# A change to a kernel

A Trainium2 kernel in raw Bass. Each change is traced through the code before it is run; then its result is given, and at the end why.

## The inputs

From the reference program:

~~~python
kernel_name = 'mk_xattn_seq_d2_seqx_r2_52de28'
~~~

The reference program's inputs, by name, type and shape:

~~~text
x: float32 [8, 512, 512]
ctx_1024: float32 [8, 512, 512]
fside_Bx1xSxS2_0: float32 [8, 1, 512, 512]
mask_Bx1x1xS2_ik0: int32 [8, 1, 1, 512]
mask_1x1xSxS_ik0: int32 [1, 1, 512, 512]
L0_xattn_w_q: float32 [512, 1024]
L0_xattn_w_k: float32 [512, 1024]
L0_xattn_w_v: float32 [512, 1024]
L0_xattn_w_o: float32 [1024, 512]
L0_xattn_ln_g: float32 [512]
L0_xattn_ln_b: float32 [512]
L1_xattn_sa_wq: float32 [512, 512]
L1_xattn_sa_bq: float32 [512]
L1_xattn_sa_wk: float32 [512, 512]
L1_xattn_sa_bk: float32 [512]
L1_xattn_sa_wv: float32 [512, 512]
L1_xattn_sa_bv: float32 [512]
L1_xattn_sa_wo: float32 [512, 512]
L1_xattn_sa_bo: float32 [512]
L1_xattn_ca_wq: float32 [512, 512]
L1_xattn_ca_bq: float32 [512]
L1_xattn_ca_wk: float32 [512, 512]
L1_xattn_ca_bk: float32 [512]
L1_xattn_ca_wv: float32 [512, 512]
L1_xattn_ca_bv: float32 [512]
L1_xattn_ca_wo: float32 [512, 512]
L1_xattn_ca_bo: float32 [512]
L1_xattn_ff_w1: float32 [2048, 512]
L1_xattn_ff_b1: float32 [2048]
L1_xattn_ff_w2: float32 [512, 2048]
L1_xattn_ff_b2: float32 [512]
L1_xattn_ln1_g: float32 [512]
L1_xattn_ln1_b: float32 [512]
L1_xattn_ln2_g: float32 [512]
L1_xattn_ln2_b: float32 [512]
L1_xattn_ln3_g: float32 [512]
L1_xattn_ln3_b: float32 [512]
~~~

## The kernel

This version passes the check below. Parts that the changes do not touch are left out, as marked.

~~~python
from contextlib import ExitStack, contextmanager
B, S, D, FF = 8, 512, 512, 2048
P = 128
NT = S // P
KT = D // P
NF = FF // P
AD = 512
NG = AD // P
COL = {"SA": 0, "CA": 12, "FF": 24, "ZERO": 40}
NCOL = 40
CONSTS = 4
ROW = {"L0": 0, "SA": 1, "CA": 2, "FF": 3}
class Stage:
    def __init__(self, name, dk, block, src, res, dst, context, bias, norm, eps, rows, cols):
        self.name, self.dk, self.block = name, dk, block
        self.src, self.res, self.dst = src, res, dst
        self.context, self.bias, self.norm, self.eps = context, bias, norm, eps
        self.rows, self.cols = rows, cols
        self.heads = AD // dk
        self.per_group = P // dk
        self.steps = self.heads * NT
        self.scale = float(dk) ** -0.5
STAGES = [
    Stage("L0a", 64, 0, "x", "x", "half", True, "side", False, 0.0, None, "ZERO"),
    Stage("L0b", 64, 4, "x", "half", "x1", True, "side", True, 1e-6, "L0", "ZERO"),
    Stage("SA", 32, 8, "x1", "x1", "x2", False, "mask", True, 1e-5, "SA", "SA"),
    Stage("CA", 32, 12, "x2", "x2", "x3", True, None, True, 1e-5, "CA", "CA"),
# ... lines 28 to 40 stand in the diff
    "SIDE",
    "MAX",
    "PV",
    "HEAD_LO",
    "X_HI",
    "GROUP_HI",
    "GROUP_LO",
# ... lines 48 to 51 left out
    "RES",
    "STATS",
    "VAR",
    "NORM",
# ... lines 56 to 61 stand in the diff
def timetable(st):
    T, NH = st.steps, st.heads
    wide = st.dk == 64
    ev = []
    def add(slot, step, what=0):
        ev.append((slot, step, what))
    def job(name, slots, later=0):
        for part, slot in enumerate(slots):
            add(slot, "JOB", (name, part))
        if name[0] != "OUT":
            add(slots[-1] + 1 + later, "J_HI", name)
            add(slots[-1] + 2 + later, "J_LO", name)
    for s in range(T):
# ... lines 75 to 92 stand in the diff
    span = T // NG
    for g in range(NG):
        at = span * (g - 1) + (0 if wide else 8)
        job(("Q", g), [at, at, at + 1, at + 1])
        k_at = at + (1 if wide else 2)
        job(("K", g), [k_at, k_at, k_at + 1, k_at + 1])
    if wide:
# ... lines 100 to 108 left out
    for tt in range(NT):
# ... lines 110 to 119 left out
        step = 1 if wide else 2
# ... lines 121 to 136 left out
    return sorted(ev, key=lambda e: (e[0], STEPS.index(e[1])))
def body_steps(st, prev, nxt):
    T = st.steps
    ev = []
    for slot, step, what in timetable(st):
# ... lines 142 to 149 left out
class Tally:
    def __init__(self, sem, unit=1, credit=0):
        self.sem, self.unit, self.credit = sem, unit, credit
        self.n, self.per, self.turn, self.marks = 0, 0, None, {}
    def next(self):
        self.n += 1
        return self.n - 1
    def mark(self, name):
        self.marks[name] = self.n - 1
    def marked(self, name):
        return self.marks.get(name)
    def done(self, n):
        v = self.unit * (n + 1) + self.credit
        return v if self.turn is None else self.turn * (self.per * self.unit) + v
class RingTally(Tally):
    def __init__(self, sems, unit=16, credit=0):
        Tally.__init__(self, None, unit, credit)
        self.sems = sems
    def slot(self, n):
        return n % len(self.sems)
    def sem_of(self, n):
        return self.sems[n % len(self.sems)]
    def done(self, n):
        R = len(self.sems)
        v = self.unit * (n // R + 1) + self.credit
        return v if self.turn is None else self.turn * (self.per // R * self.unit) + v
# ... lines 176 to 184 left out
        t.turn = None
        t.n += per * (count - 1)
        t.marks = {k: v + per * (count - 1) for k, v in t.marks.items()}
def build(nc, x, ctx_t, side, key_mask, pair_mask, w, rows, cols, out):
# ... lines 189 to 192 left out
    BIG = 3.0e38
# ... lines 194 to 197 left out
    with ExitStack() as stack:
        def sb(name, shape, dt=F32):
            return stack.enter_context(nc.sbuf_tensor(name, shape, dt))
        def sem(name):
            return stack.enter_context(nc.semaphore(name))
        W = sb("W", [P, 8, KT, D], F32R)
        R = sb("R", [P, 8, KT, D], F32R)
        cT = R[:, 0:2]
        VAL = R[:, 2:4].rearrange("p a k n -> p (a k n)").rearrange("p (k n) -> p k n", k=NT)
        PT = [R[:, 4 + 2 * i:6 + 2 * i] for i in range(2)]
        xT = sb("xT", [P, 2, KT, S], F32R)
        RAW = sb("RAW", [P, 8, D])
        xs, cs = RAW[:, 0:2], RAW[:, 2:4]
        FB = RAW[:, 4:8]
# ... lines 212 to 225 stand in the diff
        VE = sb("VE", [P, NT])
        RD = sb("RD", [P, NT])
        CONST = sb("CONST", [P, 3])
        EPS = {1e-6: 1, 1e-5: 2}
        HF = PR
        HH, HL = QK[:, :], QS.rearrange("p r c n -> p (r c) n")[:, 0:4]
        psS = stack.enter_context(nc.psum_tensor("psS", [P, 2, 512], F32))
        psT = stack.enter_context(nc.psum_tensor("psT", [P, 3, 512], F32))
        psJ = stack.enter_context(nc.psum_tensor("psJ", [P, 2, 512], F32))
        psV = stack.enter_context(nc.psum_tensor("psV", [P, 512], F32))
        xs_full = [sem(f"xs_full{i}") for i in range(2)]
        ws_full = [sem(f"ws_full{i}") for i in range(8)]
        cs_full = [sem(f"cs_full{i}") for i in range(2)]
# ... lines 239 to 246 left out
        x_hi = sem("x_hi")
        w_hi = sem("w_hi")
        w_lo = sem("w_lo")
        cs_hi = sem("cs_hi")
        cs_lo = sem("cs_lo")
        s_full = sem("s_full")
# ... lines 253 to 259 stand in the diff
        t_evac = sem("t_evac")
        pv_full = sem("pv_full")
        pv_half = sem("pv_half")
        pv_evac = sem("pv_evac")
        o_hi = sem("o_hi")
        o_lo = sem("o_lo")
        j_full = sem("j_full")
        j_hi = sem("j_hi")
        j_evac = sem("j_evac")
        mask_ready = sem("mask_ready")
        side_ready = sem("side_ready")
        res_ready = sem("res_ready")
        mv_ready = sem("mv_ready")
        var_eps = sem("var_eps")
        rstd = sem("rstd")
# ... lines 275 to 287 left out
        qs_zero = sem("qs_zero")
        def w_part(b, part):
            return (W if b < 4 else R)[:, 2 * (b % 4) + part]
        def f32(ap):
# ... lines 292 to 303 stand in the diff
            half, pair, n = name[1], name[2], st.heads // 2
            v = VAL[:, 2 * pair:2 * pair + 2].rearrange("p t (h c) -> p t h c", c=2 * st.dk)
            return v[:, :, half * n:(half + 1) * n, part * st.dk:(part + 1) * st.dk]
        def projected(st, n):
            return psJ[:, n % 2].rearrange("p (t h c) -> p t h c", t=2, c=st.dk)
# ... lines 309 to 311 left out
        def stage_loop(eng, tal, st, names, run, before_drain=lambda st: None):
            per = counts(st)
            names = names + (["cs", "cs_hi", "cs_lo"] if st.context else [])
            names = names + (["mask", "mask_ready", "side", "side_ready"] if st.bias == "side" else [])
            names = names + (["mv", "var", "rstd", "gain", "y_sum", "y_done"] if st.norm else [])
            names = names + (["res"] if st.cols != "ZERO" else [])
            run(prologue(st), 0)
            run(body_steps(st, False, True), 0)
            with turns(eng, B - 2, [(tal[k], per[k]) for k in dict.fromkeys(names) if k in tal]) as r:
                run(body_steps(st, True, True), r + 1)
            run(body_steps(st, True, False), B - 1)
            before_drain(st)
            run(drain(st), B - 1)
        block = stack.enter_context(nc.Block())
        @block.sync
        def _(sp):
            tal = dict(xs=RingTally(xs_full), x_hi=Tally(x_hi, credit=2), cs=RingTally(cs_full),
                       cs_lo=Tally(cs_lo, credit=2), ws=RingTally(ws_full), w_lo=Tally(w_lo, credit=8),
# ... lines 330 to 333 left out
            sp.dma_start(COLS[:, 0:NCOL], cols).then_inc(rows_full, 16)
            def load_x(src, b, tt):
                n = tal["x_hi"].next()
                sp.wait_ge(x_hi, tal["x_hi"].done(n - 2))
                i = tal["xs"].next()
                sp.dma_start(xs[:, tal["xs"].slot(i)], dram[src][b, tt * P:(tt + 1) * P, :]).then_inc(
                    tal["xs"].sem_of(i), 16)
            def load_w(src):
# ... lines 342 to 344 left out
                sp.dma_start(RAW[:, tal["ws"].slot(i)], src).then_inc(tal["ws"].sem_of(i), 16)
            def load_c(st, b, tt):
                n = tal["cs_lo"].next()
                sp.wait_ge(cs_lo, tal["cs_lo"].done(n - 2))
                i = tal["cs"].next()
                sp.dma_start(cs[:, tal["cs"].slot(i)], ctx_t[b, tt * P:(tt + 1) * P, :]).then_inc(
                    tal["cs"].sem_of(i), 16)
            def load_res(res, b, tt):
                i = tal["y"].next()
                sp.wait_ge(y_stored[tt], tal["y"].done(i - NT))
                sp.dma_start(Y[:, tt], dram[res][b, tt * P:(tt + 1) * P, :]).then_inc(y_full[tt], 16)
# ... lines 356 to 362 left out
            def ahead(st):
                sp.wait_ge(x_hi, tal["x_hi"].done(tal["x_hi"].n - 1))
                if st.context:
                    sp.wait_ge(cs_lo, tal["cs_lo"].done(tal["cs_lo"].n - 1))
                sp.wait_ge(s_evac, tal["s"].done(tal["s"].n - 1))
# ... lines 368 to 381 left out
            for st in STAGES:
                new_stage(tal, st)
                begin(st.rows, st.cols != "ZERO", tiles(st.block, 4))
                if st.bias == "mask":
                    for qt in range(NT):
                        i = tal["side"].next()
                        sp.dma_start(FB[:, qt].bitcast(I32), pair_mask[0, 0, qt * P:(qt + 1) * P, :]).then_inc(
                            tal["side"].sem_of(i), 16)
                def run(steps, batch):
                    for step, k, off in steps:
# ... lines 392 to 402 left out
                        elif step == "LOAD_MASK":
                            last = tal["side_ready"].marked(NT - 1)
                            if last is not None:
                                sp.wait_ge(side_ready, tal["side_ready"].done(last))
                            sp.dma_start(ROWS[:, 0].bitcast(I32), key_mask[b, 0, 0:1, :].to_broadcast([P, S])).then_inc(
                                mask_full, 16)
                        elif step == "LOAD_SIDE":
                            i = tal["side"].next()
                            last = tal["s"].marked(st.steps - NT + k)
                            if last is not None:
                                sp.wait_ge(s_evac, tal["s"].done(last))
                            sp.dma_start(FB[:, k], side[b, 0, k * P:(k + 1) * P, :]).then_inc(tal["side"].sem_of(i), 16)
# ... lines 415 to 435 left out
            with turns(sp, B - 2, [(tal[k], NT) for k in ("xs", "x_hi", "y", "y_done")]) as r:
# ... lines 437 to 441 left out
            ff_stores(B - 1)
            for tt in range(NT):
                sp.wait_ge(y_stored[tt], tal["y"].done(tal["y"].n - NT + tt))
# ... lines 445 to 451 stand in the diff
            pe.wait_ge(qs_zero, 1)
            def three(dst, a, b, first=True, last=True):
                nc.tensor.matmul(dst, a[0], b[0], start=first, stop=False)
                nc.tensor.matmul(dst, a[0], b[1], start=False, stop=False)
                return nc.tensor.matmul(dst, a[1], b[0], start=False, stop=last)
            def parts(t, kt, cols):
                return [t[:, p, kt, cols] for p in range(2)]
            def w_parts(b, kt, cols):
                return [w_part(b, p)[:, kt, cols] for p in range(2)]
            def x_turn(tt, psum=psT, ring="t", evac=t_evac, full=t_full):
                i = tal["xs"].next()
                n = tal[ring].next()
                pe.wait_ge(tal["xs"].sem_of(i), tal["xs"].done(i))
                pe.wait_ge(evac, tal[ring].done(n - 2))
                for kt in range(KT):
                    mm = nc.tensor.transpose(psum[:, n % 2, kt * P:(kt + 1) * P],
                                             xs[:, tal["xs"].slot(i), kt * P:(kt + 1) * P], ID[:, :])
                mm.then_inc(full, 1)
            def weights(count):
                for _ in range(count):
                    n = tal["w_lo"].next()
                pe.wait_ge(w_lo, tal["w_lo"].done(n))
            for st in STAGES:
                dk = st.dk
# ... lines 476 to 481 stand in the diff
                    h, qt = divmod(k, NT)
                    n = tal["s"].next()
                    if qt == 0:
                        i = tal["stack"].next()
                        pe.wait_ge(stacked, tal["stack"].done(i))
                    pe.wait_ge(s_evac, tal["s"].done(n - 2))
                    tile = slice(qt * P, (qt + 1) * P)
                    q, kk, k_lo = (QS[:, h % 2, c] for c in range(3))
                    if dk == 64:
                        nc.tensor.matmul(psS[:, n % 2], q[:, tile], kk, start=True, stop=False)
                        mm = nc.tensor.matmul(psS[:, n % 2], q[:, tile], k_lo, start=False, stop=True)
# ... lines 493 to 512 stand in the diff
                        pe.wait_ge(t_evac, tal["t"].done(tal["t"].marked(("turned", NT * h + NT - 1))))
                        pe.wait_ge(pv_evac, tal["pv"].done(n - 1))
                    if h % (st.heads // 2) == 0 and kt % 2 == 0:
                        made = tal["j"].marked(("V", h // (st.heads // 2), kt // 2))
                        pe.wait_ge(j_evac, tal["j"].done(made))
                    for p in range(2):
                        mm = nc.tensor.matmul(psV[0:2 * dk], VAL[:, kt, 2 * dk * h:2 * dk * (h + 1)],
                                              PT[h % 2][:, p, kt, :], start=(kt == 0 and p == 0),
                                              stop=(kt == NT - 1 and p == 1))
                    if kt == NT - 1:
                        mm.then_inc(pv_full, 1)
                def job(name, part):
                    if part == 0:
                        n = tal["j"].next()
                        tal["j"].mark(name)
                        if name == ("Q", 0):
                            pe.wait_ge(j_evac, tal["j"].done(tal["j"].marked(("x", NT - 1))))
                        if name == ("K", 0) and st.context:
                            pe.wait_ge(cs_lo, tal["cs_lo"].done(tal["cs_lo"].marked(NT - 1)))
                        if name == ("OUT", 0):
                            pe.wait_ge(o_lo, tal["o_lo"].done(tal["o_lo"].marked(NG - 1)))
                        pe.wait_ge(j_evac, tal["j"].done(n - 2))
                    n = tal["j"].n - 1
                    kind, last = name[0], part == KT - 1
                    if kind in "QK":
                        cols = slice(name[1] * P, (name[1] + 1) * P)
                        data, b = (xT, 0) if kind == "Q" else (src, 1)
                        mm = three(psJ[:, n % 2], w_parts(b, part, cols), parts(data, part, slice(0, S)), part == 0, last)
                    elif kind == "OUT":
                        tile = slice(name[1] * P, (name[1] + 1) * P)
                        mm = three(psJ[:, n % 2], parts(OT, part, tile), w_parts(3, part, slice(0, D)), part == 0, last)
                    else:
                        half, which = AD // 2, part // 2
                        tile = slice((2 * name[2] + which) * P, (2 * name[2] + which + 1) * P)
                        for kt in (0, 1) if part % 2 == 0 else (2, 3):
                            mm = three(psJ[:, n % 2, which * half:(which + 1) * half], parts(src, kt, tile),
                                       w_parts(2, kt, slice(name[1] * half, (name[1] + 1) * half)), kt == 0, kt == KT - 1)
                    if last:
                        mm.then_inc(j_full, 1)
                def run(steps, batch):
                    for step, k, _ in steps:
                        if step == "SCORE":
# ... lines 555 to 560 stand in the diff
                        elif step == "PV":
                            values(*k)
                        elif step == "JOB":
                            job(*k)
                        elif step == "C_LO":
                            tal["cs_lo"].next()
                            tal["cs_lo"].mark(k)
# ... lines 568 to 574 stand in the diff
            def up(f, x_last):
                n = tal["u"].next()
                if f == 0:
                    pe.wait_ge(t_evac, tal["t"].done(x_last))
                pe.wait_ge(h_full, tal["u"].done(n - 2))
                for kt in range(KT):
                    mm = three(psS[:, n % 2], w_parts(f // 4, kt, slice((f % 4) * P, (f % 4 + 1) * P)),
                               parts(xT, kt, slice(0, S)), kt == 0, kt == KT - 1)
                mm.then_inc(u_full, 1)
            def down(f):
# ... lines 585 to 590 left out
                for tt in range(NT):
                    h = [t[:, n % 4, tt * P:(tt + 1) * P] for t in (HH, HL)]
                    mm = three(acc[tt], h, w_parts(4 + f // 4, f % 4, slice(0, D)), f == 0, f == NF - 1)
                mm.then_inc(h_used, 1)
# ... lines 595 to 605 left out
            for tt in range(NT):
                x_turn(tt)
            with turns(pe, B - 1, [(tal["xs"], NT), (tal["t"], NT), (tal["u"], NF), (tal["h"], NF), (tal["acc"], NT)]):
                ff(tal["t"].n - 1, True)
# ... lines 610 to 616 stand in the diff
            act.sem_inc(h_full, 2)
            act.wait_ge(const_ready, CONSTS)
            act.wait_ge(rows_full, 16)
            def split_hi(dst, src, which, done):
                i = tal[which].next()
                act.wait_ge(tal[which].sem_of(i), tal[which].done(i))
                nc.scalar.activation(dst, src[:, tal[which].slot(i)], ACT.Copy).then_inc(done, 1)
            def x_hi_part(tt, psum=psT, ring="t", full=t_full):
                n = tal[ring].next()
                act.wait_ge(full, tal[ring].done(n))
                nc.scalar.activation(xT[:, 0, :, tt * P:(tt + 1) * P],
                                     psum[:, n % 2].rearrange("p (k t) -> p k t", k=KT), ACT.Copy).then_inc(x_hi, 1)
            for st in STAGES:
                dk = st.dk
                last = tal["j"].marked(("OUT", NT - 1))
                new_stage(tal, st)
                for b in range(4):
                    if b == 3 and last is not None:
                        act.wait_ge(j_full, tal["j"].done(last))
                    for kt in range(KT):
                        split_hi(w_part(b, 0)[:, kt], RAW, "ws", w_hi)
                def projection_hi(name):
# ... lines 639 to 642 left out
                    if kind == "Q" and used is not None:
                        act.wait_ge(stacked, tal["stack"].done(used))
                    act.wait_ge(j_full, tal["j"].done(n))
                    if kind in "QK":
                        col = bias_col(st, kind, g)
                        nc.scalar.activation(QK[:, 2 * "QK".index(kind)], psJ[:, n % 2], ACT.Identity,
                                             bias=COLS[:, col:col + 1]).then_inc(j_hi, 1)
                    else:
                        nc.scalar.activation(value_part(st, name, 0), projected(st, n), ACT.Copy).then_inc(j_hi, 1)
                def head_lo(h):
                    g, j = divmod(h, st.per_group)
                    n = tal["pv"].next()
                    act.wait_ge(pv_full, tal["pv"].done(n))
                    if j == 0:
# ... lines 657 to 682 stand in the diff
                            split_hi(cT[:, 0, k], cs, "cs", cs_hi)
                        elif step == "HEAD_LO":
                            head_lo(k)
                        elif step == "HEAD_SUM":
                            tal["pv_evac"].next()
                        elif step == "GROUP_HI":
                            group_hi(k)
                        elif step == "J_HI":
                            projection_hi(k)
                        elif step == "OUT_SUM":
                            tal["j"].next()
                            tal["j"].mark(("OUT", k))
# ... lines 695 to 701 stand in the diff
                if b == 3:
                    act.wait_ge(j_full, tal["j"].done(last))
                for kt in range(KT):
                    split_hi(w_part(b, 0)[:, kt], RAW, "ws", w_hi)
            def relu(f):
# ... lines 707 to 710 left out
                nc.scalar.activation(HF[:, n % 4], psS[:, n % 2], ACT.Relu,
                                     bias=COLS[:, COL["FF"] + f:COL["FF"] + f + 1]).then_inc(h_full, 1)
# ... lines 713 to 717 left out
                for tt in range(NT):
                    x_hi_part(tt)
            for f in range(NF):
                relu(f)
# ... lines 722 to 728 stand in the diff
                       y_sum=Tally(y_sum), mask_ready=Tally(mask_ready), mv=Tally(mv_ready), gain=Tally(y_gain))
            nc.vector.memset(CONST[:, 0:1], -0.5).then_inc(const_ready, 1)
            nc.vector.memset(CONST[:, 1:2], 1e-6).then_inc(const_ready, 1)
            nc.vector.memset(CONST[:, 2:3], 1e-5).then_inc(const_ready, 1)
            nc.vector.memset(COLS[:, NCOL:NCOL + NG], 0.0).then_inc(const_ready, 1)
            dve.sem_inc(s_evac, 2)
            dve.sem_inc(t_evac, 2)
            dve.sem_inc(pv_evac, 1)
            dve.sem_inc(j_evac, 2)
            dve.sem_inc(o_lo, 1)
            dve.sem_inc(acc_evac, NT)
            dve.sem_inc(w_lo, 8)
            dve.sem_inc(cs_lo, 2)
# ... lines 742 to 744 left out
            def x_lo_part(tt, psum=psT, ring="t", evac=t_evac):
                n = tal[ring].next()
                i = tal["x_hi"].next()
                dve.wait_ge(x_hi, tal["x_hi"].done(i))
                hi, lo = (xT[:, p, :, tt * P:(tt + 1) * P] for p in range(2))
                nc.vector.tensor_tensor(lo, psum[:, n % 2].rearrange("p (k t) -> p k t", k=KT), f32(hi),
                                        ALU.subtract).then_inc(evac, 1)
            def split_lo(dst, hi, src, ring, which, split, done):
                n = tal[which].next()
                dve.wait_ge(split, tal[which].done(n))
                nc.vector.tensor_tensor(dst, src[:, n % ring], f32(hi), ALU.subtract).then_inc(done, 1)
# ... lines 756 to 762 left out
            def normalise(tt):
# ... lines 764 to 767 left out
                nc.vector.scalar_tensor_tensor(out=Y[:, tt], in0=Y[:, tt], scalar=MV[:, tt, 0:1], in1=ROWS[:, 1],
                                               op0=ALU.subtract, op1=ALU.mult).then_inc(y_gain, 1)
                dve.wait_ge(rstd, tal["rstd"].done(n))
                dve.wait_ge(y_gain, tal["gain"].done(i))
                nc.vector.scalar_tensor_tensor(out=Y[:, tt], in0=Y[:, tt], scalar=RD[:, tt:tt + 1], in1=ROWS[:, 2],
                                               op0=ALU.mult, op1=ALU.add).then_inc(y_done, 1)
            rows_seen = 16
            for st in STAGES:
                dk = st.dk
# ... lines 777 to 783 left out
                if st.bias == "mask":
                    for qt in range(NT):
                        i = tal["side"].next()
                        dve.wait_ge(side_full[qt], tal["side"].done(i))
                        nc.vector.tensor_scalar(FB[:, qt], FB[:, qt].bitcast(I32), 0.0, -FILL, ALU.is_equal,
                                                ALU.mult).then_inc(conv_done, 1)
                    dve.wait_ge(conv_done, NT)
                    gate()
                def largest(k):
                    n = tal["s"].next()
                    if st.bias == "side" and k < NT:
                        i = tal["side_ready"].marked(k)
                        dve.wait_ge(side_ready, tal["side_ready"].done(i))
                    dve.wait_ge(s_full, tal["s"].done(n))
# ... lines 798 to 807 stand in the diff
                    tal["j_own"].next()
                    i = tal["j_hi"].next()
                    kind, g = name[0], name[1]
                    dve.wait_ge(j_hi, tal["j_hi"].done(i))
                    if kind in "QK":
                        col, qk = bias_col(st, kind, g), 2 * "QK".index(kind)
                        nc.vector.scalar_tensor_tensor(
                            out=QK[:, qk + 1], in0=psJ[:, n % 2], scalar=COLS[:, col:col + 1], in1=f32(QK[:, qk]),
                            op0=ALU.add, op1=ALU.subtract).then_inc(j_evac, 1)
                    else:
                        nc.vector.tensor_tensor(value_part(st, name, 1), projected(st, n), f32(value_part(st, name, 0)),
                                                ALU.subtract).then_inc(j_evac, 1)
# ... lines 820 to 828 stand in the diff
                    dve.wait_ge(o_hi, tal["o_hi"].done(i))
                    nc.vector.scalar_tensor_tensor(
                        out=OT[:, 1, g], in0=OG[:, :], scalar=COLS[:, col:col + 1], in1=f32(OT[:, 0, g]),
                        op0=ALU.add, op1=ALU.subtract).then_inc(o_lo, 1)
                def out_sum(tt):
                    n = tal["j"].next()
                    tal["j_own"].next()
                    tal["j_own"].mark(tt)
                    i = tal["y"].next()
                    dve.wait_ge(j_full, tal["j"].done(n))
                    if st.cols != "ZERO":
                        m = tal["res"].next()
                        dve.wait_ge(res_ready, tal["res"].done(m))
                    else:
                        dve.wait_ge(y_full[tt], tal["y"].done(i))
                    nc.vector.tensor_tensor(Y[:, tt], psJ[:, n % 2], Y[:, tt], ALU.add).then_inc(j_evac, 1)
                def run(steps, batch):
                    for step, k, _ in steps:
                        if step == "P_LO":
                            h, qt = divmod(k, NT)
                            n = tal["t"].next()
# ... lines 850 to 864 stand in the diff
                            tal["side_ready"].mark(k)
                            dve.wait_ge(side_full[k], tal["side"].done(i))
                            if k == 0:
                                dve.wait_ge(mask_ready, tal["mask_ready"].done(tal["mask_ready"].n - 1))
                            nc.vector.scalar_tensor_tensor(out=FB[:, k], in0=FB[:, k], scalar=1.0 / st.scale, in1=ROWS[:, 0],
                                                           op0=ALU.mult, op1=ALU.add).then_inc(side_ready, 1)
                        elif step == "MAX":
                            largest(k)
                        elif step == "HEAD_SUM":
# ... lines 874 to 884 left out
                        elif step == "NORM":
                            if st.norm:
                                normalise(k)
                            else:
                                dve.wait_ge(j_evac, tal["j_own"].done(tal["j_own"].marked(k)))
                                dve.sem_inc(y_norm, 1)
                        elif step == "ROWMASK":
                            i = tal["mask"].next()
                            tal["mask_ready"].next()
# ... lines 894 to 900 stand in the diff
            for b in range(8):
                for kt in range(KT):
                    split_lo(w_part(b, 1)[:, kt], w_part(b, 0)[:, kt], RAW, 8, "w_hi", w_hi, w_lo)
            rows_seen += 48
            dve.wait_ge(rows_full, rows_seen)
            def hidden(f):
# ... lines 907 to 912 left out
                dve.wait_ge(h_hi, tal["hi"].done(m))
                nc.vector.tensor_tensor(HL[:, n % 4], HF[:, n % 4], f32(HH[:, n % 4]), ALU.subtract).then_inc(h_lo, 1)
            def sums():
                dve.wait_ge(h_used, tal["used"].done(tal["used"].n - 1))
                for tt in range(NT):
# ... lines 918 to 920 left out
                    dve.wait_ge(res_ready, tal["res"].done(m))
# ... lines 922 to 938 left out
            per = dict(x_hi=NT, t=NT, h=NF, used=NF, hi=NF, res=NT, acc_own=NT, rstd=NT, y_sum=NT, mv=NT, gain=NT)
# ... lines 940 to 943 left out
                statistics(tt)
            for tt in range(NT):
                normalise(tt)
# ... lines 947 to 957 stand in the diff
            def issued(which):
                last_op[0] = which
                tal[which].next()
            nc.gpsimd.memset(ID[:, :], 0.0).then_inc(ident_zero, 1)
            pool.wait_ge(ident_zero, 1)
            nc.gpsimd.affine_select(out=ID[:, :], in_=ID[:, :], compare_op=ALU.not_equal, fill=1.0, base=0,
# ... lines 964 to 970 left out
            def residual(tt):
# ... lines 972 to 975 left out
                nc.gpsimd.tensor_tensor(Y[:, tt], Y[:, tt], ROWS[:, 0], ALU.add).then_inc(res_ready, 1)
            def deviation(tt, eps):
# ... lines 978 to 985 left out
                nc.gpsimd.tensor_tensor(RD[:, tt:tt + 1], VE[:, tt:tt + 1], CONST[:, 0:1], ALU.pow).then_inc(rstd, 1)
            rows_seen = 16
            for st in STAGES:
                new_stage(tal, st)
                if st.name == "SA":
                    pool.wait_ge(s_full, tal["s"].done(tal["s"].n - 1))
# ... lines 992 to 997 left out
                def stack_piece(h, piece):
                    if piece == 0:
                        if h % st.per_group == 0:
                            split = tal["j"].marked(("K", h // st.per_group))
                            pool.wait_ge(j_evac, tal["j"].done(split))
                        used = tal["s"].marked((h - 2) % st.heads * NT + NT - 1)
                        if used is not None:
                            pool.wait_ge(s_full, tal["s"].done(used))
# ... lines 1006 to 1008 left out
                    dk, j = st.dk, h % st.per_group
                    src = f32(QK[j * dk:(j + 1) * dk])
                    dst = QS[:, h % 2]
                    pair = [src[:, 0:3:2], src[:, 1:3], src[:, 3] if dk == 64 else src[:, 0:4:3]][piece]
                    to = dst[0:dk, 2] if dk == 64 and piece == 2 else dst[piece * dk:(piece + 1) * dk, 0:2]
                    nc.gpsimd.tensor_scalar(to, pair, 1.0, 1.0, ALU.mult, ALU.mult).then_inc(stacked, 1)
                def run(steps, batch):
                    for step, k, _ in steps:
                        if step == "SCORE":
                            tal["s"].next()
                            tal["s"].mark(k)
                        elif step in ("J_LO", "X_LO", "OUT_SUM"):
                            tal["j"].next()
# ... lines 1022 to 1040 stand in the diff
            pool.wait_ge(rows_full, rows_seen)
            for tt in range(NT):
                residual(tt)
            with turns(pool, B - 1, [(tal[k], NT) for k in ("y", "mv", "var", "res", "rstd")]):
# ... lines 1045 to 1093 left out
~~~

## The check

Each version is built for the chip and then run in the instruction-level simulator with its race detector on. The run must end, and the outputs must be finite and agree with the reference within bounds. A version can fail by a data race, a semaphore race, a deadlock, NaN or inf, wrong values, a read of memory that it has not written, or a refusal by the build. The simulator fills memory that was never written with NaN and refuses most reads of bytes that still belong to an earlier tile.

## Change 1, to the kernel above

~~~diff
--- before.py
+++ after.py
@@ -28,13 +28,16 @@
 ]
 FF_BLOCK, FF_EPS = 16, 1e-5
 STEPS = [
-    "PROB",
     "P_LO",
+    "RECIP",
+    "SPREAD",
     "X_LO",
     "HEAD_SUM",
     "J_LO",
     "OUT_SUM",
+    "SCALE",
     "P_HI",
+    "PASS",
     "EXP",
     "SCORE",
     "X_TURN",
@@ -56,6 +59,7 @@
     "ROWMASK",
     "JOB",
     "TURN",
+    "R_TURN",
     "LOAD_X", "LOAD_C", "LOAD_MASK", "LOAD_SIDE", "LOAD_RES",
     "STORE",
 ]
@@ -75,18 +79,23 @@
         add(s, "SCORE", s)
         add(s, "MAX", s)
         add(s + 1, "EXP", s)
-        add(s + 2, "PROB", s)
-        add(s + 3, "TURN", s)
-        add(s + 4, "P_HI", s)
-        add(s + 5, "P_LO", s)
+        add(s + 2, "TURN", s)
+        add(s + 3, "P_HI", s)
+        add(s + 4, "P_LO", s)
     for h in range(NH):
         for kt in range(NT):
-            add(NT * h + (9, 9, 10, 10)[kt], "PV", (h, kt))
-        add(NT * h + 11, "HEAD_LO", h)
-        add(NT * h + 12, "HEAD_SUM", h)
+            add(NT * h + (8, 8, 9, 9)[kt], "PV", (h, kt))
+        add(NT * h + 10, "HEAD_LO", h)
+        add(NT * h + 11, "HEAD_SUM", h)
         if h % st.per_group == st.per_group - 1:
-            add(NT * h + 13, "GROUP_HI", h // st.per_group)
-            add(NT * h + 14, "GROUP_LO", h // st.per_group)
+            g = h // st.per_group
+            add(NT * h + 5, "RECIP", g)
+            add(NT * h + 6, "SPREAD", g)
+            add(NT * h + 10, "R_TURN", g)
+            add(NT * h + 11, "PASS", g)
+            add(NT * h + 12, "SCALE", g)
+            add(NT * h + 13, "GROUP_HI", g)
+            add(NT * h + 14, "GROUP_LO", g)
         for piece in range(3):
             first = (-4, -3, -2) if wide else (-3, -2, -2)
             add(NT * h + (first[piece] if h % st.per_group == 0 else piece - 5), "STACK", (h, piece))
@@ -212,14 +221,15 @@
         QK = sb("QK", [P, 4, S], F32R)
         QS = sb("QS", [P, 2, 3, S], F32R)
         PR = sb("PR", [P, 4, S])
+        RB = PR[:, 3]
         OT = sb("OT", [P, 2, NG, S], F32R)
         OG = sb("OG", [P, S])
         Y = sb("Y", [P, NT, D])
         ROWS = sb("ROWS", [P, 3, D])
         COLS = sb("COLS", [P, NCOL + NG])
         MN = sb("MN", [P, 8])
-        SM = sb("SM", [P, 8])
-        RS = sb("RS", [P, 8])
+        SM = sb("SM", [P, 2, 4 * NT])
+        RS = sb("RS", [P, 2, 4 * NT])
         ID = sb("ID", [P, P])
         ST = sb("ST", [P, NT, 6])
         MV = sb("MV", [P, NT, 2])
@@ -253,7 +263,7 @@
         s_evac = sem("s_evac")
         exp_done = sem("exp_done")
         recip_done = sem("recip_done")
-        p_ready = sem("p_ready")
+        r_spread = sem("r_spread")
         stacked = sem("stacked")
         t_full = sem("t_full")
         t_hi = sem("t_hi")
@@ -292,12 +302,26 @@
             return ap.bitcast(F32)
         def counts(st):
             T, H = st.steps, st.heads
-            return dict(xs=NT, x_hi=NT, cs=KT, cs_hi=KT, cs_lo=KT, s=T, s_full=T, exp=T, recip=T, p=T, t=T, t_hi=T,
-                        pv=H, pv_half=H, pv_evac=H, o_hi=NG, o_lo=NG, j=2 * NG + 3 * NT, j_own=2 * NG + 3 * NT,
+            return dict(xs=NT, x_hi=NT, cs=KT, cs_hi=KT, cs_lo=KT, s=T, s_full=T, exp=T, recip=NG, spread=NG, t=T + NG, t_hi=T,
+                        pv=H, pv_half=H, pv_own=H, pv_evac=H, t_own=T + NG, o_hi=NG, o_lo=NG, j=2 * NG + 3 * NT, j_own=2 * NG + 3 * NT,
                         j_hi=2 * NG + NT, stack=H, pieces=3 * H, mask=1, mask_ready=1, side=NT, side_ready=NT, res=NT, y=NT, mv=NT,
                         var=NT, rstd=NT, y_norm=NT, gain=NT, y_done=NT, y_sum=NT)
-        def turned(st, k):
-            return psT[:, 1 if k == st.steps - 1 else k % 3]
+        def turned(place):
+            return psT[:, place]
+        def places(st):
+            T = st.steps
+            order = sorted([((k + 2) % T, 0, k) for k in range(T)] +
+                           [((NT * (g + 1) * st.per_group - NT + 10) % T, 1, ("R", g)) for g in range(NG)])
+            return {what: i % 3 for i, (_, _, what) in enumerate(order)}
+        def beside(st):
+            return (7, 15) if st.dk == 64 else (7,)
+        def prob(st, k):
+            if k in beside(st):
+                return PR[:, 3]
+            return PR[:, (k - sum(1 for b in beside(st) if b < k)) % 3]
+        def row_sums(st, t, g):
+            n = st.per_group * NT
+            return t[:, g % 2, 0:n].rearrange("p (t j) -> p t j", j=st.per_group)
         def bias_col(st, which, g):
             return COL[st.cols] + (0 if st.cols == "ZERO" else "QKV".index(which) * NG) + g
         def value_part(st, name, part):
@@ -445,7 +469,7 @@
         @block.tensor
         def _(pe):
             tal = dict(xs=RingTally(xs_full), w_lo=Tally(w_lo, credit=8), cs_lo=Tally(cs_lo, credit=2), s=Tally(s_evac, credit=2),
-                       p=Tally(p_ready), t=Tally(t_evac, credit=2), pv=Tally(pv_evac, credit=1),
+                       exp=Tally(exp_done), spread=Tally(r_spread), t=Tally(t_evac, credit=2), pv=Tally(pv_evac, credit=1),
                        o_lo=Tally(o_lo, credit=1), j=Tally(j_evac, credit=2), stack=Tally(stacked, unit=3))
             pe.sem_inc(h_used, 4)
             pe.wait_ge(ident_ready, 1)
@@ -476,6 +500,8 @@
                 src = cT if st.context else xT
                 new_stage(tal, st)
                 weights(4 * KT)
+                if tal["t"].n:
+                    pe.wait_ge(t_evac, tal["t"].done(tal["t"].n - 1))
                 if st.dk == 32:
                     pe.wait_ge(qs_zero, 2)
                 def score(k):
@@ -493,20 +519,29 @@
                     else:
                         mm = nc.tensor.matmul(psS[:, n % 2], q[:, tile], kk, start=True, stop=True)
                     mm.then_inc(s_full, 1)
-                def turn(k):
-                    n = tal["t"].next()
-                    i = tal["p"].next()
-                    pe.wait_ge(p_ready, tal["p"].done(i))
-                    slot = 1 if k == st.steps - 1 else k % 3
-                    last = tal["t"].marked(("slot", slot))
+                place = places(st)
+                def turn_place(what):
+                    tal["t"].next()
+                    last = tal["t"].marked(("place", place[what]))
                     if last is not None:
                         pe.wait_ge(t_evac, tal["t"].done(last))
-                    tal["t"].mark(("slot", slot))
+                    tal["t"].mark(("place", place[what]))
+                    return turned(place[what])
+                def turn(k):
+                    i = tal["exp"].next()
+                    pe.wait_ge(exp_done, tal["exp"].done(i))
+                    dst = turn_place(k)
                     for kt in range(NT):
-                        mm = nc.tensor.transpose(turned(st, k)[:, kt * P:(kt + 1) * P], PR[:, k % 4, kt * P:(kt + 1) * P],
-                                                 ID[:, :])
+                        mm = nc.tensor.transpose(dst[:, kt * P:(kt + 1) * P], prob(st, k)[:, kt * P:(kt + 1) * P], ID[:, :])
                     mm.then_inc(t_full, 1)
                     tal["t"].mark(("turned", k))
+                def turn_reciprocals(g):
+                    i = tal["spread"].next()
+                    pe.wait_ge(r_spread, tal["spread"].done(i))
+                    dst = turn_place(("R", g))
+                    for tt in range(NT):
+                        mm = nc.tensor.transpose(dst[:, tt * P:(tt + 1) * P], RB[:, tt * P:(tt + 1) * P], ID[:, :])
+                    mm.then_inc(t_full, 1)
                 def values(h, kt):
                     if kt == 0:
                         n = tal["pv"].next()
@@ -555,6 +590,8 @@
                             score(k)
                         elif step == "TURN":
                             turn(k)
+                        elif step == "R_TURN":
+                            turn_reciprocals(k)
                         elif step == "X_TURN":
                             x_turn(k, psJ, "j", j_evac, j_full)
                             tal["j"].mark(("x", k))
@@ -568,7 +605,7 @@
                         elif step == "GROUP_LO":
                             tal["o_lo"].next()
                             tal["o_lo"].mark(k)
-                stage_loop(pe, tal, st, ["xs", "s", "p", "t", "pv", "o_lo", "j", "stack"], run)
+                stage_loop(pe, tal, st, ["xs", "s", "exp", "spread", "t", "pv", "o_lo", "j", "stack"], run)
             tal.update(u=Tally(h_full, credit=2), h=Tally(h_lo, credit=4), acc=Tally(acc_evac, credit=NT))
             weights(8 * KT)
             acc = [psJ[:, 0], psJ[:, 1], psV[:, :], psT[:, 2]]
@@ -610,7 +647,7 @@
             ff(tal["t"].n - 1, False)
         @block.scalar
         def _(act):
-            tal = dict(ws=RingTally(ws_full), cs=RingTally(cs_full), t=Tally(t_full), s=Tally(s_evac, credit=2), pv=Tally(pv_full),
+            tal = dict(ws=RingTally(ws_full), cs=RingTally(cs_full), t=Tally(t_full), t_own=Tally(t_evac, credit=2), s=Tally(s_evac, credit=2), pv=Tally(pv_full),
                        o_lo=Tally(o_lo, credit=1), pv_evac=Tally(pv_evac, credit=1), j=Tally(j_full),
                        stack=Tally(stacked, unit=3))
             act.sem_inc(x_hi, 2)
@@ -657,26 +694,35 @@
                         i = tal["o_lo"].next()
                         act.wait_ge(o_lo, tal["o_lo"].done(i - 1))
                     nc.scalar.activation(OG[j * dk:(j + 1) * dk, :], psV[dk:2 * dk], ACT.Copy).then_inc(pv_half, 1)
+                place = places(st)
                 def group_hi(g):
                     last = tal["j"].marked(("OUT", NT - 1))
                     if g == 0 and last is not None:
                         act.wait_ge(j_full, tal["j"].done(last))
                     col = bias_col(st, "V", g)
-                    act.wait_ge(pv_evac, tal["pv_evac"].done(tal["pv_evac"].n - 1))
+                    act.wait_ge(t_evac, tal["t_own"].done(tal["t_own"].marked(("R", g))))
                     nc.scalar.activation(OT[:, 0, g], OG[:, :], ACT.Identity, bias=COLS[:, col:col + 1]).then_inc(o_hi, 1)
                 def run(steps, batch):
                     for step, k, _ in steps:
                         if step == "EXP":
                             n = tal["s"].next()
                             act.wait_ge(s_evac, tal["s"].done(n))
-                            nc.scalar.activation(PR[:, k % 4], PR[:, k % 4], ACT.Exp, bias=MN[:, k % 8:k % 8 + 1], scale=-1.0,
-                                                 accum_out=SM[:, k % 8:k % 8 + 1]).then_inc(exp_done, 1)
+                            h, qt = divmod(k, NT)
+                            g, j = divmod(h, st.per_group)
+                            nc.scalar.activation(prob(st, k), prob(st, k), ACT.Exp, bias=MN[:, k % 8:k % 8 + 1], scale=-1.0,
+                                                 accum_out=row_sums(st, SM, g)[:, qt, j:j + 1]).then_inc(exp_done, 1)
                         elif step == "P_HI":
                             h, qt = divmod(k, NT)
                             n = tal["t"].next()
+                            tal["t_own"].next()
                             act.wait_ge(t_full, tal["t"].done(n))
                             nc.scalar.activation(PT[h % 2][:, 0, :, qt * P:(qt + 1) * P],
-                                                 turned(st, k).rearrange("p (k t) -> p k t", k=NT), ACT.Copy).then_inc(t_hi, 1)
+                                                 turned(place[k]).rearrange("p (k t) -> p k t", k=NT),
+                                                 ACT.Copy).then_inc(t_hi, 1)
+                        elif step == "PASS":
+                            tal["t"].next()
+                            tal["t_own"].next()
+                            tal["t_own"].mark(("R", k))
                         elif step == "X_HI":
                             x_hi_part(k, psJ, "j", j_full)
                         elif step == "C_HI":
@@ -695,7 +741,7 @@
                         elif step == "STACK" and k[1] == 2:
                             tal["stack"].next()
                             tal["stack"].mark(k[0])
-                stage_loop(act, tal, st, ["t", "s", "pv", "o_lo", "pv_evac", "j", "stack"], run)
+                stage_loop(act, tal, st, ["t", "t_own", "s", "pv", "o_lo", "pv_evac", "j", "stack"], run)
             tal.update(u=Tally(u_full), h=Tally(h_lo, credit=4))
             last = tal["j"].marked(("OUT", NT - 1))
             for b in range(8):
@@ -722,7 +768,7 @@
         @block.vector
         def _(dve):
             tal = dict(x_hi=Tally(x_hi, credit=2), w_hi=Tally(w_hi), cs_hi=Tally(cs_hi), s=Tally(s_full), exp=Tally(exp_done),
-                       t_hi=Tally(t_hi), t=Tally(t_full), pv_half=Tally(pv_half), pv=Tally(pv_full), o_hi=Tally(o_hi),
+                       t_hi=Tally(t_hi), t=Tally(t_full), pv_half=Tally(pv_half), pv_own=Tally(pv_evac, credit=1), o_hi=Tally(o_hi),
                        j=Tally(j_full), j_hi=Tally(j_hi), j_own=Tally(j_evac, credit=2),
                        acc_own=Tally(acc_evac, credit=NT), mask=Tally(mask_full, unit=16), side=RingTally(side_full),
                        side_ready=Tally(side_ready), y=RingTally(y_full), res=Tally(res_ready), rstd=Tally(rstd),
@@ -798,10 +844,10 @@
                     if st.bias:
                         gate()
                         nc.vector.tensor_tensor_reduce(
-                            out=PR[:, k % 4], in0=psS[:, n % 2], in1=FB[:, k % NT], scale=-st.scale, scalar=BIG,
+                            out=prob(st, k), in0=psS[:, n % 2], in1=FB[:, k % NT], scale=-st.scale, scalar=BIG,
                             op0=ALU.add, op1=ALU.min, accum_out=MN[:, k % 8:k % 8 + 1]).then_inc(s_evac, 1)
                     else:
-                        nc.vector.tensor_scalar(PR[:, k % 4], psS[:, n % 2], -st.scale, None, ALU.mult, ALU.min,
+                        nc.vector.tensor_scalar(prob(st, k), psS[:, n % 2], -st.scale, None, ALU.mult, ALU.min,
                                                 accum_out=MN[:, k % 8:k % 8 + 1]).then_inc(s_evac, 1)
                 def projection_lo(name):
                     n = tal["j"].next()
@@ -820,9 +866,20 @@
                 def head_sum(h):
                     j = h % st.per_group
                     n = tal["pv_half"].next()
+                    tal["pv_own"].next()
                     og = OG[j * dk:(j + 1) * dk, :]
                     dve.wait_ge(pv_half, tal["pv_half"].done(n))
                     nc.vector.tensor_tensor(og, psV[0:dk], og, ALU.add).then_inc(pv_evac, 1)
+                place = places(st)
+                def row_reciprocals(g):
+                    i = tal["exp"].marked(NT * ((g + 1) * st.per_group - 1) + NT - 1)
+                    dve.wait_ge(exp_done, tal["exp"].done(i))
+                    nc.vector.reciprocal(row_sums(st, RS, g), row_sums(st, SM, g)).then_inc(recip_done, 1)
+                def scale_group(g):
+                    n = tal["t"].next()
+                    dve.wait_ge(t_full, tal["t"].done(n))
+                    dve.wait_ge(pv_evac, tal["pv_own"].done(tal["pv_own"].n - 1))
+                    nc.vector.tensor_tensor(OG[:, :], turned(place["R", g]), OG[:, :], ALU.mult).then_inc(t_evac, 1)
                 def group_lo(g):
                     i = tal["o_hi"].next()
                     col = bias_col(st, "V", g)
@@ -850,15 +907,18 @@
                             i = tal["t_hi"].next()
                             dve.wait_ge(t_hi, tal["t_hi"].done(i))
                             hi, lo = (PT[h % 2][:, p, :, qt * P:(qt + 1) * P] for p in range(2))
-                            nc.vector.tensor_tensor(lo, turned(st, k).rearrange("p (k t) -> p k t", k=NT), f32(hi),
+                            nc.vector.tensor_tensor(lo, turned(place[k]).rearrange("p (k t) -> p k t", k=NT), f32(hi),
                                                     ALU.subtract).then_inc(t_evac, 1)
                         elif step == "X_LO":
                             tal["j_own"].next()
                             x_lo_part(k, psJ, "j", j_evac)
-                        elif step == "PROB":
-                            n = tal["exp"].next()
-                            dve.wait_ge(exp_done, tal["exp"].done(n))
-                            nc.vector.reciprocal(RS[:, k % 8:k % 8 + 1], SM[:, k % 8:k % 8 + 1]).then_inc(recip_done, 1)
+                        elif step == "EXP":
+                            tal["exp"].next()
+                            tal["exp"].mark(k)
+                        elif step == "RECIP":
+                            row_reciprocals(k)
+                        elif step == "SCALE":
+                            scale_group(k)
                         elif step == "SIDE":
                             i = tal["side"].next()
                             tal["side_ready"].next()
@@ -894,7 +954,7 @@
                             dve.wait_ge(mask_full, tal["mask"].done(i))
                             nc.vector.tensor_scalar(ROWS[:, 0], ROWS[:, 0].bitcast(I32), 0.0, -FILL, ALU.is_equal,
                                                     ALU.mult).then_inc(mask_ready, 1)
-                stage_loop(dve, tal, st, ["x_hi", "s", "exp", "t_hi", "t", "pv_half", "o_hi", "j", "j_hi", "j_own", "y"],
+                stage_loop(dve, tal, st, ["x_hi", "s", "exp", "t_hi", "t", "pv_half", "pv_own", "o_hi", "j", "j_hi", "j_own", "y"],
                            run)
             tal.update(h=Tally(h_full, credit=2), used=Tally(h_used, credit=4), hi=Tally(h_hi))
             acc = [psJ[:, 0], psJ[:, 1], psV[:, :], psT[:, 2]]
@@ -947,11 +1007,11 @@
         @block.gpsimd
         def _(pool):
             tal = dict(recip=Tally(recip_done), y=RingTally(y_full), mv=Tally(mv_ready), var=Tally(var_eps),
-                       j=Tally(j_evac, credit=2), s=Tally(s_full), p=Tally(p_ready), pieces=Tally(stacked),
+                       j=Tally(j_evac, credit=2), s=Tally(s_full), spread=Tally(r_spread), t=Tally(t_full), pieces=Tally(stacked),
                        res=Tally(res_ready), rstd=Tally(rstd))
             last_op = [None]
             def settle(shifts):
-                sems = dict(p=p_ready, pieces=stacked, res=res_ready, rstd=rstd)
+                sems = dict(spread=r_spread, pieces=stacked, res=res_ready, rstd=rstd)
                 if last_op[0] and (shifts or last_op[0] == "pieces"):
                     own = tal[last_op[0]]
                     pool.wait_ge(sems[last_op[0]], own.done(own.n - 1))
@@ -1022,19 +1082,26 @@
                             tal["j"].mark(k)
                         elif step == "STACK":
                             stack_piece(*k)
-                        elif step == "PROB":
+                        elif step in ("TURN", "R_TURN"):
+                            tal["t"].next()
+                            if step == "TURN" and k in beside(st):
+                                tal["t"].mark("beside")
+                        elif step == "SPREAD":
                             n = tal["recip"].next()
                             settle(False)
                             pool.wait_ge(recip_done, tal["recip"].done(n))
+                            if tal["t"].marked("beside") is not None:
+                                pool.wait_ge(t_full, tal["t"].done(tal["t"].marked("beside")))
                             gate()
-                            issued("p")
-                            nc.gpsimd.tensor_scalar(PR[:, k % 4], PR[:, k % 4], RS[:, k % 8:k % 8 + 1], 1.0, ALU.mult,
-                                                    ALU.mult).then_inc(p_ready, 1)
+                            issued("spread")
+                            wide = row_sums(st, RS, k).unsqueeze(3).to_broadcast([P, NT, st.per_group, st.dk])
+                            nc.gpsimd.tensor_scalar(RB[:, :].rearrange("p (t j d) -> p t j d", t=NT, j=st.per_group), wide,
+                                                    1.0, 1.0, ALU.mult, ALU.mult).then_inc(r_spread, 1)
                         elif step == "RES" and st.cols != "ZERO":
                             residual(k)
                         elif step == "VAR" and st.norm:
                             deviation(k, st.eps)
-                stage_loop(pool, tal, st, ["recip", "j", "s", "p", "pieces"] + (["y"] if st.cols != "ZERO" else []), run)
+                stage_loop(pool, tal, st, ["recip", "j", "s", "spread", "t", "pieces"] + (["y"] if st.cols != "ZERO" else []), run)
                 if st.cols == "ZERO":
                     tal["y"].n += B * NT
             rows_seen += 48
~~~

### Trace

1. The diff, in order.
   - STEPS loses PROB and gains RECIP, SPREAD, SCALE, PASS, R_TURN.
   - The timetable moves TURN/P_HI/P_LO, PV, HEAD_LO and HEAD_SUM one slot earlier. Per group it adds RECIP at NT*h+5, SPREAD +6, R_TURN +10, PASS +11 and SCALE +12.
   - `RB = PR[:, 3]`; SM and RS grow to [P,2,16]; `p_ready` becomes `r_spread`.
   - `counts`, `places`, `prob`, `row_sums` are changed or new.
   - PE: TURN waits `exp_done`; `turn_reciprocals` and a stage-start `t_evac` wait are new.
   - ACT: sums go into SM, PASS counts, and GROUP_HI waits `t_evac`.
   - DVE: grouped reciprocals and `scale_group`.
   - Pool: a broadcast into RB replaces the scaling of each PR.

2. Arithmetic. P is no longer normalised. `RB` is viewed as (t j d), with t stride per_group*dk = 128. RB[q, t*128 + j*dk + d] is the reciprocal of head j, query tile t. Transposing each 128-column tile gives [j*dk+d, q], which is OG's layout (`OG[j*dk:(j+1)*dk]`). EXP writes its sum to `row_sums(st, SM, g)[:, qt, j:j+1]`, the same indices. The V bias is added in GROUP_HI after the scaling, so O/sum + bias holds.

3. Does PR rotation survive three places plus one? For dk=64, T=32 and two steps are beside: k=5,6,7,8,9,10 take places 2,0,3,1,2,0. T-2=30 and, for dk=32, T-1=63 both divide by 3, so the wrap is continuous. MAX(k) reuses the place of k-3 or older. TURN(k-3) is issued in slot k-1 and SCORE(k) in slot k. `dve.wait_ge(s_full, ...)` therefore follows the transpose, because the Trainium skill's TensorE page has matmuls complete in program order.

4. RB against PR[3], dk=64. Prob 7 occupies slots 7–9, SPREAD 0 is slot 10 and R_TURN 0 is slot 14. Prob 15 occupies 15–17, SPREAD 1 is 18, R_TURN 1 is 22. SPREAD 2 is 26, R_TURN 2 is 30, SPREAD 3 is 34 and R_TURN 3 is 38, which is slot 6 of the next batch; prob 7 follows at 7. dk=32: SPREAD 18, 34, 50, 66; R_TURN 22, 38, 54, 70 (slot 6). No interval overlaps.

5. What orders them? MAX(7) and MAX(15) wait on a SCORE issued after the preceding R_TURN. SPREAD after a beside TURN has `pool.wait_ge(t_full, ... marked("beside"))`. SPREAD 2 after R_TURN 1 has no direct wait. Its `recip_done` needs exp 23, which needs MAX 23, then SCORE 23 in slot 23, after R_TURN 1 in slot 22. SPREAD 3 goes through SCORE 31 after slot 30. Ordered.

6. SM and RS reuse. Group g+2 starts EXP at slot 8g+17, waiting for MAX at 8g+16, behind RECIP g at 8g+9 on VectorE's strict FIFO. For RS, RECIP g+2 at 8g+25 follows MAXes whose SCOREs come after R_TURN g, which waited `r_spread`. Four groups keep parity over batches.

7. Do the t counters agree? PE: TURN(4h+8) then R_TURN in slot 4h+10, since TURN precedes R_TURN in STEPS. ACT: P_HI(4h+8) then PASS in 4h+11. DVE: P_LO(4h+8) then SCALE in 4h+12. Pool counts TURN and R_TURN as PE does. Every list has T+NG per batch, and each `stage_loop` name list of PE, ACT, DVE and Pool carries `t`; `t_own`, `pv_own` and `spread` are carried too.

8. psT places. For T=32 there are 36 items, 36 % 3 = 0. For T=64 there are 68, 68 % 3 = 2, so a place returns after two items at the wrap: k=60 holds place 0 and k=62 takes place 0. Does it overwrite? `turn_place` waits `t_evac` on the place's own mark. P_LO(60) is the first DVE step of slot 64 and needs only P_HI of slot 63, so TURN(62) in slot 64 neither races nor locks. After R, TURN(4h+11) at slot 4h+13 waits SCALE at 4h+12. The first body lacks R 3, but labels, not counts, pick the place, and the marks at body end match the steady ones.

9. Stage change and FF. The new stage waits all earlier `t_evac`. FF's x_turn begins at an even n (36*16+68*16): psT[0] waits item n-2 and psT[1] waits n-1, which is R 3 in place 1 (index 7). Place 2 was released earlier still. Closed by `pe.wait_ge(evac, tal[ring].done(n - 2))`.

10. OG. HEAD_LO(h+1) and GROUP_LO now share slot 4h+14. Can they lock? ACT's HEAD_LO waits `o_lo`. DVE reaches GROUP_LO after P_LO (P_HI of slot 13) and MAX (SCORE of slot 14), neither behind that HEAD_LO, and `o_hi` came from slot 13. SCALE in slot 12 needs R_TURN from slot 10 and HEAD_SUM from slot 11 through `pv_own`; GROUP_HI in 13 waits the marked `t_evac`. The chain only goes backward.

11. PT and PV. PV(h) at 4h+8 waits P_LO(4h+3) of slot 4h+7. P_HI(4h) of slot 4h+3 follows TURN at 4h+2, behind PV(h-2) at 4h+1. PV(h+1) at 4h+12 waits HEAD_SUM at 4h+11. The V job slots are left out, so whether V is projected by slot 8 rests on unseen lines; the `j_evac` wait is kept, so earlier PV cannot race.

12. Removed waits. PE lost `p_ready` but gained `exp_done`, which orders the in-place exponentials before the transpose. ACT in slot s still waits on a TURN of slot s-1, so writes that leaned on this (C_HI into cT) keep the cover. Pool lost its per-step `recip_done`; `stack_piece` keeps its `j_evac` and `s_full` waits.

13. Operands and space. The Pool op reads RS through a zero-step innermost dimension, partition plus three free dimensions, all in SBUF, with an equal-shaped output. SCALE has one PSUM and one SBUF input, both from partition 0. Space: the large tensors come to 220 KiB = 225280 B, the small ones to 956 B before; +192 B gives 226428 of 229376. A 16 KiB carveout would already have refused the passing kernel, so the limit lies above.

14. Weighing. No fault is found in the printed lines. The riskiest access is SPREAD 2 into RB after R_TURN 1, with no direct wait; a line closing it is `dve.wait_ge(exp_done, tal["exp"].done(i))`, through SCORE 23. What remains uncertain is the hidden V job timing. The forecast is a pass.

Verdict before the run: it passes the check (chance of passing: 82 in 100).

### Result

The version passed the check. It also gave the right result on a Trainium2 chip.

## Why change 1 passed

A near version deadlocked:

~~~text
DeadlockException: Deadlock detected!
simulate(): machine quiescent with 14 timeline(s) still parked — deadlock:
  Core 0: DVE waits for PE, PE waits for DVE.
  The program has branches, so an instruction said to be still to come may never run.
  Core 0: DVE is stuck at I-21054 (EventSemaphore, just before kernel.py:845): s_full (Sem134) is 583 and must be >= 584. PE I-6746 (Matmult, kernel.py:519) adds 1 on each pass of its loop, and PE is stuck in that loop at I-6920; 319 more instructions would add to it.
[cut]
~~~

From that version to this one:

~~~diff
--- before.py
+++ after.py
@@ -310,6 +310,7 @@
             return psT[:, place]
         def places(st):
-            order = sorted([(k + 2, 0, k) for k in range(st.steps)] +
-                           [(NT * (g + 1) * st.per_group - NT + 10, 1, ("R", g)) for g in range(NG)])
+            T = st.steps
+            order = sorted([((k + 2) % T, 0, k) for k in range(T)] +
+                           [((NT * (g + 1) * st.per_group - NT + 10) % T, 1, ("R", g)) for g in range(NG)])
             return {what: i % 3 for i, (_, _, what) in enumerate(order)}
         def beside(st):
~~~

The rule comes from the code. `turn_place` reserves a psT place and waits `t_evac` for that place's last user, so that user's release must not need work queued on PE behind the wait; here `places` secures this by ranking items in the order in which PE issues them, across the batch wrap too. R 3 is issued at slot T+6, which the next batch's body runs as slot 6, just after TURN(4). The near version sorted it last.

With T=64 that gave R 3 index 67, place 1, the place of k=4 (index 4). By the printed `turn_place`, `R_TURN` then waited for P_LO(4), due on DVE in slot 8. DVE first had to pass MAX(7) in slot 7, whose SCORE(7) stood behind that wait on PE.

The message fits. Two stages of 32*8 scores give 512, and 583-512=71=64+7, so `s_full` must reach 584 for k=7 of SA's second batch. At T=32, R 3 had index 35, place 2, last used by k=2, whose P_LO runs in slot 6. That explains why L0a and L0b got through.

The `% T` in `order` ranks the items from k=62 at slot 0. k=4 gets index 6, place 0, and R 3 gets index 7, place 1, last used by k=2 (index 4). P_LO(2) comes early in slot 6 and needs only P_HI(2) of slot 5. For place 2, TURN(5) waits only for P_LO(3) of slot 7.

The trace in hindsight. The forecast was right. Step 8 came closest: it tested the T=64 wrap (k=60 to k=62) and the TURN that follows a SCALE, and both hold on recount. It did not test R 3's own claim on a place in slot 6 against P_LO(2), nor quote the `% T` that makes it safe; step 9 uses index 7 without that test. Step 14 named SPREAD 2 as the riskiest access, whose chain through SCORE 23 does hold. Step 11 left the V job slots to lines left out. The pass settles that doubt for the checked inputs, and the space total of step 13, 226428 bytes, was accepted.

To carry over. When places are assigned by a sorted order in a software pipeline that wraps over batches, rank the items by their slot modulo the period, and for each late item check that its place's last user is released before any engine needs the work queued behind the wait. Do this for each period, since T=32 hid what T=64 showed.
